# A change to a kernel

A Trainium2 kernel in raw Bass. Each change is traced through the code before it is run; then its result is given, and at the end why.

## The inputs

From the reference program:

~~~python
kernel_name = 'mk_xattn_ffn_d1_seqx_r2_d386d2'
~~~

The reference program's inputs, by name, type and shape:

~~~text
x: float32 [1, 4096, 512]
ctx_2048: float32 [1, 3202, 1024]
mask_BxS2_if0: int32 [1, 3202]
L0_xattn_W_in: float32 [512, 512]
L0_xattn_b_in: float32 [512]
L0_xattn_g_res: float32 [512]
L0_xattn_g_init: float32 [1024]
L0_ffn_w1: float32 [512, 2048]
L0_ffn_b1: float32 [2048]
L0_ffn_w2: float32 [2048, 512]
L0_ffn_b2: float32 [512]
~~~

## The kernel

This version passes the check below. Parts that the changes do not touch are left out, as marked.

~~~python
import math
from contextlib import ExitStack
import concourse.bass as bass
from concourse import mybir
ALU = mybir.AluOpType
ACT = mybir.ActivationFunctionType
F32 = mybir.dt.float32
F32R = mybir.dt.float32r
BF16 = mybir.dt.bfloat16
I32 = mybir.dt.int32
U32 = mybir.dt.uint32
P = 128
S, D, HID = 4096, 512, 2048
CTX, DG = 3202, 1024
TI = 4
GR = P * TI
NG = S // GR
NT = S // P
K = D // P
M = HID // P
XR = 16
SR = 4
R = 4
# ... lines 24 to 27 left out
NA = 2
STEP = BLK - HIST
# ... lines 30 to 32 left out
STORED = 16
MJ = 26
WCH = 8
WC = 2048
# ... lines 37 to 41 left out
B_COEF = math.exp(-0.001)
CREDIT = 2
ONE = 1
def wait_apart(engine, sem, value):
    engine.wait_ge(sem, value)
    engine.nop(nofuse=True)
# ... lines 48 to 61 left out
def xattn_ffn(nc, x, ctx, mask, w_in, b_in, g_res, g_init, w1, b1, w2, b2, out):
# ... lines 63 to 70 left out
    table = nc.dram_tensor("scan_table", [NB * STEP, D], F32, kind="Internal").ap()
    es = ExitStack()
    with es:
        def sb(name, shape, dt=F32):
            return es.enter_context(nc.sbuf_tensor(name, shape, dt))
# ... lines 76 to 78 left out
        KB = 1024
        SLAB = HEAD + (16 + 8 + 8 + 8 + 2 + 8 + 8 + 8 + 4) * KB
        slab = sb("slab", [P, SLAB // 4])
# ... lines 82 to 94 left out
        xt_hi = place("xt_hi", [P, K, GR], F32R, 8 * KB)
        xt_lo = place("xt_lo", [P, K, GR], F32R, 8 * KB)
        win_hi = place("win_hi", [P, K, D], F32R, offset=w_lo_at + 6 * WC * 4)
        win_lo = place("win_lo", [P, K, D], F32R, offset=w_lo_at + 7 * WC * 4)
# ... lines 99 to 107 left out
        cl = place("cl", [P, R, D], F32, 8 * KB)
# ... lines 109 to 112 left out
        oh_p = place("oh_p", [P, MJ, P], BF16, offset=w_hi_at + 5 * WC * 4)
        win_raw = place("win_raw", [P, K, D], F32, offset=w_hi_at + 4 * WC * 4)
        early_at = [x_next_at]
        def early(name, shape, dt=F32):
            t = place(name, shape, dt, offset=early_at[0])
            n = 2 if dt == BF16 else 4
            for v in shape[1:]:
                n *= v
            early_at[0] += -(-n // 32) * 32
            assert early_at[0] <= x_next_at + 8 * KB
            return t
        oh_q = early("oh_q", [P, MJ, NT], BF16)
        ch_all = place("ch_all", [P, R, D], F32, offset=x_cur_at)
        cl_next = place("cl_next", [P, R, D], F32, offset=w_lo_at + 5 * WC * 4)
        ch_next = place("ch_next", [P, R, D], F32, offset=w_hi_at)
        def xa(t):
            return (xa_odd if t // 8 % 2 else xa_even)[:, t % 8, :]
        b_in_b = sb("b_in_b", [P, D])
        b2_b = sb("b2_b", [P, D])
        g_init_b = sb("g_init_b", [P, D])
        ident = sb("ident", [P, P])
        tri = early("tri", [P, P])
# ... lines 135 to 141 stand in the diff
        st_a = sb("st_a", [P, 2, 6])
        mv_a = sb("mv_a", [P, XR, 2])
        va_a = sb("va_a", [P, 2])
        ra = sb("ra", [P, XR])
        mr_a = sb("mr_a", [P, 2])
        na_bias = sb("na_bias", [P, XR])
        st_b = sb("st_b", [P, TI, 6])
        mv_b = sb("mv_b", [P, TI, 2])
        va_b = sb("va_b", [P, TI])
        rb = sb("rb", [P, TI])
        ss_h = sb("ss_h", [P, R])
        ss_l = sb("ss_l", [P, R])
        ss_h_next = sb("ss_h_next", [P, R])
        ss_l_next = sb("ss_l_next", [P, R])
        ss = sb("ss", [P, R])
        rc = sb("rc", [P, R])
        mask_i = early("mask_i", [P, MJ], I32)
        part_i = early("part_i", [P, 3, MJ], I32)
        part_f = early("part_f", [P, 3, MJ])
        cum_f = early("cum_f", [P, 3, MJ])
        one_row = early("one_row", [P, MJ])
        cum_i = early("cum_i", [P, 3, MJ], I32)
        ia = early("ia", [P, MJ], I32)
        ib = early("ib", [P, MJ], I32)
# ... lines 166 to 173 stand in the diff
        plug_f = early("plug_f", [P, NG, TI])
        plug = sb("plug", [P, NT], I32)
        idx = sb("idx", [P, TI], I32)
        def bank(name):
# ... lines 178 to 180 left out
        acc = [bank(f"acc{i}") for i in range(TI)]
        first_bank = [t_bank[0], t_bank[1], acc[2]]
        p_bank = [acc[0], acc[1], h_bank[1]]
# ... lines 184 to 188 left out
        x1_stored = [sem(f"x1_stored{i}") for i in range(SR)]
# ... lines 190 to 196 left out
        table_stored = sem("table_stored")
# ... lines 198 to 204 left out
        onehots = sem("onehots")
# ... lines 206 to 229 left out
        rc_ready = sem("rc_ready")
        scaled = sem("scaled")
# ... lines 232 to 234 left out
        g_scaled = sem("g_scaled")
# ... lines 236 to 243 left out
        pool_self = sem("pool_self")
# ... lines 245 to 248 left out
        def _(sp):
            sp.dma_start(xa(0), x_v[0, :, 0, :]).then_inc(xa_loaded[0], 16)
            for i in range(2):
                c = slice(i * D // 2, (i + 1) * D // 2)
                sp.dma_start(win_raw[:, :, c], win_v[:, :, c]).then_inc(win_loaded[i], 16)
            wait_apart(sp, mask_cleared, 1)
            full = CTX // MJ
            sp.dma_start(mask_i[0:full, :], mask_v[0:full * MJ].rearrange("(p j) -> p j", j=MJ)).then_inc(mask_loaded, 16)
            sp.dma_start(mask_i[full:full + 1, 0:CTX - full * MJ],
                         mask_v[full * MJ:CTX].rearrange("(p j) -> p j", p=1)).then_inc(mask_loaded, 16)
            def load_tile(t):
                sp.dma_start(xa(t), x_v[t // TI, :, t % TI, :]).then_inc(xa_loaded[t % XR], 16)
            def load_first_rows(dst, cols, loaded):
                p = ZEROS // R
                n = R - ZEROS % R
                sp.dma_start(dst[p:p + 1, R - n:R, :], ctx_v[0:n, cols].rearrange("(p j) d -> p j d", p=1))\
                    .then_inc(loaded, 16)
                sp.dma_start(dst[p + 1:P, :, :], ctx_v[n:BLK - ZEROS, cols].rearrange("(p j) d -> p j d", j=R))\
                    .then_inc(loaded, 16)
            def block_rows(b):
                return ctx_v[bass.ds(block_start(b), BLK), :].rearrange("(p j) d -> p j d", j=R)
            def load_low_half(b):
                sp.dma_start(cl[:], block_rows(b)[:, :, 0:D]).then_inc(cl_loaded, 16)
            def load_high_half(b, j):
                wait_apart(sp, sq_done, R * b + j - 1)
                sp.dma_start(ch[:, j % 2, :], block_rows(b)[:, j, D:DG]).then_inc(ch_loaded[j % 2], 16)
            def store_block(b, src):
                wait_apart(sp, block_ready, b + 1)
                sp.dma_start(table[bass.ds(STEP * b, STEP), :].rearrange("(p j) d -> p j d", j=R),
                             src[HP:P, :, :]).then_inc(table_stored, 16)
            def load_w1(q):
                c = slice(q * D, (q + 1) * D)
                sp.dma_start(w_raw[:, 0:K, c], w1_v[:, :, c]).then_inc(w1_loaded[q], 16)
            def load_w2(c):
                sp.dma_start(w_raw[:, 4 + c, :].rearrange("p (m n) -> p m n", m=4), w2_v[c, :, :, :])\
                    .then_inc(w2_loaded[c], 16)
            def store_x1(t):
                wait_apart(sp, acc_read, t + 1)
                sp.dma_start(x1_dram[t // TI, :, t % TI, :], xa(t)).then_inc(x1_stored[t % SR], 16)
            def wait_x1(t):
                wait_apart(sp, x1_stored[t % SR], 16 * (t // SR + 1))
            sp.sem_inc(table_stored, STORED)
            for t in range(1, 8):
                load_tile(t)
            wait_apart(sp, zeroed, 2)
            load_first_rows(ch_all, slice(D, DG), ch_all_loaded)
            load_tile(8)
            load_first_rows(cl, slice(0, D), cl_loaded)
            load_tile(9)
            sp.dma_start(ch_next[:], block_rows(1)[:, :, D:DG]).then_inc(ch_next_loaded, 16)
            sp.dma_start(cl_next[:], block_rows(1)[:, :, 0:D]).then_inc(cl_next_loaded, 16)
            for t in range(NT):
                if t > 0:
                    store_x1(t - 1)
                if t + 10 < NT:
# ... lines 304 to 333 stand in the diff
            def group(g, scan, more, prep):
                if scan:
                    b = NA + g
                    load_high_half(b, 2)
                    load_high_half(b, 3)
                if prep:
                    wait_apart(sp, x_cur_ready, g + 1)
                    sp.dma_start(x_next[:], x1_dram[g + 1, :, :, :]).then_inc(x_next_loaded, 16)
                if scan:
                    store_block(b, cl)
                if more:
                    wait_apart(sp, table_stored, STORED + 16 * (NA + g + 1))
                    load_high_half(NA + g + 1, 0)
                    load_high_half(NA + g + 1, 1)
                    load_low_half(NA + g + 1)
                for i in range(TI):
                    wait_apart(sp, acc_read, NT + TI * g + i + 1)
                    sp.dma_start(out_v[g, :, i, :], x_cur[:, i, :]).then_inc(out_stored, 16)
            with sp.Fori(0, NB - NA - 1) as g:
                group(g, True, True, True)
            group(NB - NA - 1, True, False, True)
            with sp.Fori(NB - NA, NG - 1) as g:
                group(g, False, False, True)
            group(NG - 1, False, False, False)
            wait_apart(sp, out_stored, 16 * TI * NG)
            wait_apart(sp, table_stored, STORED + 16 * NB)
        @block.gpsimd
        def _(pool):
            own = Tally(pool_self)
            def step(ins):
                wait_apart(pool, pool_self, own.inc(ins))
# ... lines 365 to 374 left out
            pool.iota(iota_p[:], [[1, P]], base=0, channel_multiplier=0,
                      allow_small_or_imprecise_dtypes=True).then_inc(consts_made, 1)
            pool.memset(neg_half[:], -0.5).then_inc(pool_self, 1)
            own.n += 1
            def band_part(q):
                step(pool.affine_select(out=band[:], in_=band[:], compare_op=ALU.not_equal, fill=A ** (R * q),
                                        base=q + 1, pattern=[[-1, P]], channel_multiplier=1))
            def scales(t0, n):
                u = slice(t0 % XR, t0 % XR + n)
                wait_apart(pool, mv_a_ready, t0 + n)
                step(pool.tensor_scalar(va_a[:, 0:n], mv_a[:, u, 1], 1.0 + RMS_EPS, LN_EPS * RMS_EPS, ALU.mult, ALU.add))
                step(pool.tensor_tensor(ra[:, u], va_a[:, 0:n], neg_half[:, 0:n], ALU.pow))
                step(pool.tensor_tensor(mr_a[:, 0:n], mv_a[:, u, 0], ra[:, u], ALU.mult))
                pool.tensor_scalar(na_bias[:, u], mr_a[:, 0:n], -1.0, 1.0, ALU.mult, ALU.mult).then_inc(ra_ready, n)
            def low_w1(q, k, high_ready):
                pool.wait_ge(w_hi_done, high_ready)
                r = slice(q * D, (q + 1) * D)
                pool.tensor_tensor(w_lo[:, k, r], w_raw[:, k, r], w_hi[:, k, r].bitcast(F32),
                                   ALU.subtract).then_inc(w1_ready, 1)
            def low_w2(c, q, high_ready):
                pool.wait_ge(w_hi_done, high_ready)
                r = slice(q * D, (q + 1) * D)
                pool.tensor_tensor(w_lo[:, 4 + c, r], w_raw[:, 4 + c, r], w_hi[:, 4 + c, r].bitcast(F32),
                                   ALU.subtract).then_inc(w2_ready, 1)
            def context_scale(b, sum_h, sum_l):
                pool.wait_ge(sq_done, R * b + R)
                step(pool.tensor_tensor(ss[:], sum_h[:], sum_l[:], ALU.add))
                step(pool.tensor_scalar(ss[:], ss[:], 1.0 / DG, RMS_EPS, ALU.mult, ALU.add))
                step(pool.tensor_tensor(rc[:], ss[:], neg_half[:], ALU.pow))
                pool.tensor_scalar(rc[:], rc[:], B_COEF, 1.0, ALU.mult, ALU.mult).then_inc(rc_ready, 1)
            def times_g_init(b, j, rows):
                pool.wait_ge(sq_done, R * b + j + 1)
                pool.tensor_tensor(rows[:, j, :], rows[:, j, :], g_init_b[:], ALU.mult).then_inc(g_scaled, 1)
            def gather_indices(g):
                step(pool.tensor_copy(idx[:], plug[:, bass.ds(TI * g, TI)]))
            def add_bias(i):
                step(pool.tensor_tensor(x_next[:, i, :], x_next[:, i, :], b_in_b[:], ALU.add))
            def add_context(g, i, blocks):
                rows = table[0:STEP * blocks, :]
                pool.indirect_dma_start(x_next[:, i, :], None, rows, bass.IndirectOffsetOnAxis(
                    ap=idx[:, i:i + 1].bitcast(U32), axis=0), compute_op=ALU.add).then_inc(gathered[i], 16)
            def group_scale(g):
                wait_apart(pool, mv_b_ready, TI * (g + 1))
                step(pool.tensor_scalar(va_b[:], mv_b[:, :, 1], LN_EPS, 1.0, ALU.add, ALU.mult))
# ... lines 419 to 434 stand in the diff
                    times_g_init(0, t - 5, cl)
                if t == 8:
                    context_scale(0, ss_h, ss_l)
                if 9 <= t <= 12:
# ... lines 439 to 468 stand in the diff
                    context_scale(NA + g, ss_h, ss_l)
                pool.wait_ge(n_b_ready, TI * (g + 1))
                if not isinstance(g, int) or g > 0:
                    pool.wait_ge(out_stored, 16 * TI * g)
# ... lines 473 to 479 stand in the diff
                if prep:
                    gather_indices(g + 1)
                    pool.wait_ge(x_next_loaded, 16 * (g + 2))
                    for i in range(TI):
                        add_bias(i)
                if first:
                    for q in range(4):
                        low_w2(2, q, 6)
                if prep:
                    blocks = NA + g + 1 if scan else NB
                    wait_apart(pool, table_stored, STORED + 16 * blocks)
                    for i in range(TI):
                        add_context(g + 1, i, blocks)
                    group_scale(g + 1)
            for g in range(NB - NA):
                group(g, True, True)
            with pool.Fori(NB - NA, NG - 1) as g:
                own.looped(g, NB - NA, 1 + TI + 1)
                group(g, False, True)
            own.left(NG - 1 - (NB - NA))
            group(NG - 1, False, False)
        @block.scalar
        def _(act):
# ... lines 503 to 506 left out
            def load_w1(q):
                c = slice(q * D, (q + 1) * D)
                act.dma_start(w_raw[:, 0:K, c], w1_v[:, :, c]).then_inc(w1_loaded[q], 16)
# ... lines 510 to 512 left out
            def high_w1(q):
                c = slice(q * D, (q + 1) * D)
                act.wait_ge(w1_loaded[q], 16)
                act.activation(w_hi[:, 0:K, c], w_raw[:, 0:K, c], ACT.Copy).then_inc(w_hi_done, 1)
            def high_w2(c):
                act.wait_ge(w2_loaded[c], 16)
                act.activation(w_hi[:, 4 + c, :], w_raw[:, 4 + c, :], ACT.Copy).then_inc(w_hi_done, 1)
# ... lines 520 to 522 left out
            def tile_norm(t):
# ... lines 524 to 527 left out
                act.activation(n_rows[:, t % TI, :], xa(t), ACT.Identity, bias=na_bias[:, u:u + 1],
                               scale=ra[:, u:u + 1]).then_inc(n_ready, 1)
            def tile_high(t):
                act.wait_ge(t_done, t + 1)
                if t >= HB:
                    act.wait_ge(h_used, t - HB + 1)
                act.activation(h_hi[:, t % HB, :], first_bank[t % 3][:], ACT.Copy).then_inc(t_hi, 1)
            def squares(j, high, rows, sum_h, sum_l):
                v = own.inc(act.activation(high, high, ACT.Square, accum_out=sum_h[:, j:j + 1]))
                act.wait_ge(act_self, v)
                act.activation(high, rows[:, j, :], ACT.Square, accum_out=sum_l[:, j:j + 1]).then_inc(sq_done, 1)
            def scale_rows(b, rows, js):
                if 0 in js:
                    act.wait_ge(rc_ready, b + 1)
                for j in js:
                    act.wait_ge(g_scaled, R * b + j + 1)
                    act.activation(rows[:, j, :], rows[:, j, :], ACT.Copy, scale=rc[:, j:j + 1]).then_inc(scaled, 1)
            def transposed_high(g, i):
                act.wait_ge(t_done, NT + TI * g + i + 1)
                act.activation(xt_hi[:, :, i * P:(i + 1) * P], t_bank[i % 2][:].rearrange("p (k r) -> p k r", k=K),
                               ACT.Copy).then_inc(t_hi, 1)
            tile_norm(0)
            act.wait_ge(g_res_loaded, 16)
            for k in range(K):
                act.wait_ge(win_t, k + 1)
                act.activation(win_hi[:, k, :], acc[k][:], ACT.Copy, scale=g_res_c[:, k:k + 1]).then_inc(win_hi_done, 1)
            tile_high(0)
            tile_norm(1)
            for v, src in ((g_init_b, g_init[0:D]), (b_in_b, b_in), (b2_b, b2)):
                act.dma_start(v[:], src.rearrange("(a n) -> a n", a=1).to_broadcast([P, D])).then_inc(small_loaded, 16)
            act.dma_start(b1_c[:], b1.rearrange("(m p) -> p m", p=P),
                          allow_slow_non_contiguous=True).then_inc(small_loaded, 16)
            tile_high(1)
            tile_norm(2)
            for t in range(NT):
                if t + 2 < NT:
# ... lines 564 to 575 stand in the diff
                        act.wait_ge(cl_loaded, 32)
                    squares(t - 5, ch_all[:, t - 5, :], cl, ss_h, ss_l)
                if 9 <= t <= 12:
                    if t == 9:
# ... lines 580 to 597 stand in the diff
                    transposed_high(0, 0)
                    transposed_high(0, 1)
                if t == 31:
                    transposed_high(0, 2)
                    transposed_high(0, 3)
            act.wait_ge(small_loaded, 16 * 4)
            def group(g, scan, prep):
                first = isinstance(g, int) and g == 0
                for m in range(M):
                    act.wait_ge(ffn1_done, M * g + m + 1)
                    if prep and m == M - 1:
                        transposed_high(g + 1, 0)
                        transposed_high(g + 1, 1)
                    act.wait_ge(h_used, NT + M * g + m - HB + 1)
# ... lines 612 to 620 stand in the diff
                            squares(j, ch[:, j % 2, :], cl, ss_h, ss_l)
                    if scan and m == 4:
                        scale_rows(NA + g, cl, range(R))
                    if first:
                        if m == 5:
                            high_w1(2)
                        if m == 7:
                            for j in range(SR):
                                act.wait_ge(x1_stored[j], 16 * NT // SR)
                            high_w2(2)
                        if m == 8:
                            high_w1(3)
                        if m == 10:
                            high_w2(3)
# ... lines 635 to 638 left out
            with act.Fori(1, NB - NA) as g:
                own.looped(g, 1, R)
                group(g, True, True)
            own.left(NB - NA - 1)
            with act.Fori(NB - NA, NG - 1) as g:
# ... lines 644 to 646 left out
        def _(pe):
            pe.wait_ge(consts_made, 4)
            for k in range(K):
                pe.wait_ge(win_loaded[k // 2], 16)
                for c in range(K):
                    ins = nc.tensor.transpose(acc[k][:, c * P:(c + 1) * P], win_raw[:, c, k * P:(k + 1) * P], ident[:])
                ins.then_inc(win_t, 1)
            def transpose_first(t):
                pe.wait_ge(n_ready, t + 1)
                if t >= 3:
                    pe.wait_ge(t_lo, t - 2)
                elif t == 2:
                    pe.wait_ge(win_lo_done, K)
                for k in range(K):
                    ins = nc.tensor.transpose(first_bank[t % 3][:, k * P:(k + 1) * P],
                                              n_rows[:, t % TI, k * P:(k + 1) * P], ident[:])
                ins.then_inc(t_done, 1)
            def split_product(dst, a_hi, a_lo, b_hi, b_lo, first, final):
                nc.tensor.matmul(dst, a_hi, b_hi, start=first, stop=False)
                nc.tensor.matmul(dst, a_hi, b_lo, start=False, stop=False)
                return nc.tensor.matmul(dst, a_lo, b_hi, start=False, stop=final)
            def project(t):
                pe.wait_ge(t_lo, t + 1)
                if t >= 3:
                    pe.wait_ge(acc_read, t - 2)
                for k in range(K):
                    c = slice(k * P, (k + 1) * P)
                    if t == 0:
                        pe.wait_ge(win_hi_done, k + 1)
                        pe.wait_ge(win_lo_done, k + 1)
                    ins = split_product(p_bank[t % 3][:], h_hi[:, t % HB, c], h_lo[:, t % HB, c],
                                        win_hi[:, k, :], win_lo[:, k, :], k == 0, k == K - 1)
                ins.then_inc(h_used, 1)
            def carry(b, rows, dst):
                pe.wait_ge(l3_ready, b + 1)
                nc.tensor.matmul(dst, band[:], rows[:, R - 1, :], start=True, stop=True).then_inc(carried, 1)
# ... lines 683 to 685 left out
            def count_positions():
                pe.wait_ge(onehots, 3)
                for j in range(MJ):
                    ins = nc.tensor.matmul(h_bank[0][:, 0:NT], oh_p[:, j, :], oh_q[:, j, :], start=(j == 0), stop=(j == MJ - 1))
                ins.then_inc(counted, 1)
            def count_before():
                pe.wait_ge(cnt_ready, 1)
                nc.tensor.matmul(h_bank[0][:, 64:64 + NG], tri[:], row_tot[:], start=True, stop=True)
                nc.tensor.matmul(h_bank[0][:, 96:96 + NG], ones[:], row_tot[:], start=True, stop=True).then_inc(cnt_summed, 1)
            def transpose_second(g, i):
                pe.wait_ge(n_b_ready, TI * g + i + 1)
                pe.wait_ge(t_lo, NT + TI * g + i - 1)
                for k in range(K):
                    ins = nc.tensor.transpose(t_bank[i % 2][:, k * P:(k + 1) * P], n_rows[:, i, k * P:(k + 1) * P], ident[:])
# ... lines 700 to 708 stand in the diff
                    mask_totals()
# ... lines 710 to 720 stand in the diff
                    transpose_second(0, 1)
                if t == 31:
                    transpose_second(0, 2)
                    transpose_second(0, 3)
                project(t)
            pe.wait_ge(acc_read, NT - 2)
            pe.wait_ge(block_ready, NA)
            def ffn1(g, m):
# ... lines 729 to 734 left out
                if m == 0:
                    pe.wait_ge(t_hi, NT + TI * (g + 1))
                    pe.wait_ge(t_lo, NT + TI * (g + 1))
                for k in range(K):
                    c = slice(m * P, (m + 1) * P)
                    ins = split_product(h_bank[m % 2][:], w_hi[:, k, c], w_lo[:, k, c], xt_hi[:, k, :], xt_lo[:, k, :],
                                        k == 0, k == K - 1)
                ins.then_inc(ffn1_done, 1)
            def ffn2(g, m):
                pe.wait_ge(h_split, ONE + M * g + m + 1)
                if m == 0:
                    pe.wait_ge(acc_read, NT + TI * g)
# ... lines 747 to 751 left out
                for i in range(TI):
                    s = slice(i * P, (i + 1) * P)
                    ins = split_product(acc[i][:], h_hi[:, m % HB, s], h_lo[:, m % HB, s], w_hi[:, c, r], w_lo[:, c, r],
# ... lines 755 to 758 left out
            def group(g, scan, prep):
                for m in range(M):
# ... lines 761 to 766 left out
                    if scan and m == 6:
                        carry(NA + g, cl, t_bank[0][:])
# ... lines 769 to 773 left out
            with pe.Fori(0, NB - NA) as g:
# ... lines 775 to 779 left out
        def _(dve):
            own = Tally(dve_self)
            def step(ins):
                dve.wait_ge(dve_self, own.inc(ins))
# ... lines 784 to 786 left out
            def tile_stats(t):
                dve.wait_ge(xa_loaded[t % XR], 16 * (t // XR) + 16)
                wait_apart(dve, dve_self, own.inc(dve.bn_stats(st_a[:, t % 2, :], xa(t))))
                dve.bn_aggr(mv_a[:, t % XR, :], st_a[:, t % 2, :]).then_inc(mv_a_ready, 1)
# ... lines 791 to 797 left out
            def scan_row(b, rows, j):
                if j == 1:
                    dve.wait_ge(scaled, R * b + R)
                ins = dve.scalar_tensor_tensor(rows[:, j, :], rows[:, j - 1, :], A, rows[:, j, :], ALU.mult, ALU.add)
                if j == R - 1:
                    ins.then_inc(l3_ready, 1)
                else:
                    step(ins)
            def add_carry(b, carry, rows, js):
                if 0 in js:
                    dve.wait_ge(carried, b + 1)
                for j in js:
                    ins = dve.scalar_tensor_tensor(rows[:, j, :], carry, A ** (j + 1), rows[:, j, :], ALU.mult, ALU.add)
                if R - 1 in js:
                    ins.then_inc(block_ready, 1)
            def bits(out_, in_, a, op0, b=None, op1=None):
                if op1 is None:
                    step(dve.tensor_scalar(out_, in_, a, None, op0))
                else:
                    step(dve.tensor_scalar(out_, in_, a, b, op0, op1))
            def mask_parts():
# ... lines 819 to 822 left out
                step(dve.tensor_copy(part_f[:], part_i[:]))
                for v in range(3):
                    step(dve.tensor_tensor_scan(cum_f[:, v, :], one_row[:], part_f[:, v, :], 0.0, ALU.mult, ALU.add))
                dve.tensor_copy(part_f[:, :, 0], cum_f[:, :, MJ - 1]).then_inc(tot_ready, 1)
            def mask_positions():
                dve.wait_ge(tot_summed, 1)
                step(dve.tensor_tensor(cum_f[:], cum_f[:], h_bank[0][:, 64:67].unsqueeze(2).to_broadcast([P, 3, MJ]), ALU.add))
                step(dve.tensor_copy(cum_i[:], cum_f[:]))
            def mask_carries():
                bits(ia[:], cum_i[:, 0, :], 11, ALU.logical_shift_right)
                step(dve.tensor_tensor(ib[:], cum_f[:, 1, :], ia[:], ALU.add))
                bits(ia[:], ib[:], 11, ALU.logical_shift_right)
                step(dve.tensor_tensor(ic[:], cum_f[:, 2, :], ia[:], ALU.add))
# ... lines 836 to 838 left out
                step(dve.tensor_tensor(ia[:], cum_i[:, 0, :], cum_i[:, 1, :], ALU.bitwise_or))
                step(dve.tensor_tensor(ia[:], ia[:], cum_i[:, 2, :], ALU.bitwise_or))
            def mask_places():
                step(dve.tensor_copy(fa[:], ia[:]))
                step(dve.tensor_scalar(fa[:], fa[:], -1.0, None, ALU.add))
                step(dve.tensor_scalar(fb[:], fa[:], 0.0, float(S), ALU.is_lt, ALU.mult))
# ... lines 845 to 851 stand in the diff
                bits(ic[:], ia[:], TI - 1, ALU.bitwise_and)
                step(dve.tensor_tensor(ib[:], ib[:], ic[:], ALU.bitwise_or))
                step(dve.tensor_copy(pos_q[:], ib[:]))
# ... lines 855 to 864 stand in the diff
                    dve.wait_ge(win_hi_done, k + 1)
                    dve.scalar_tensor_tensor(win_lo[:, k, :], acc[k][:], g_res_c[:, k:k + 1], win_hi[:, k, :].bitcast(F32),
                                             ALU.mult, ALU.subtract).then_inc(win_lo_done, 1)
            def count_rows():
                dve.wait_ge(counted, 1)
                step(dve.tensor_scalar(cnt[:].rearrange("p g i -> p (g i)"), h_bank[0][:, 0:NT], 1.0, None, ALU.min))
                for i in range(1, TI):
                    step(dve.tensor_tensor(cnt[:, :, i], cnt[:, :, i], cnt[:, :, i - 1], ALU.add))
                dve.tensor_copy(row_tot[:], cnt[:, :, TI - 1]).then_inc(cnt_ready, 1)
            def finish_plug():
                dve.wait_ge(cnt_summed, 1)
                step(dve.tensor_copy(grp[:], h_bank[0][:, 96:96 + NG]))
                step(dve.tensor_tensor_scan(fa[:, 0:NG], one_row[:, 0:NG], grp[:], -1.0, ALU.mult, ALU.add))
                step(dve.tensor_tensor(fa[:, 0:NG], fa[:, 0:NG], grp[:], ALU.subtract))
                step(dve.tensor_tensor(fa[:, 0:NG], fa[:, 0:NG], h_bank[0][:, 64:64 + NG], ALU.add))
                step(dve.tensor_tensor(plug_f[:], cnt[:], fa[:, 0:NG].unsqueeze(2).to_broadcast([P, NG, TI]), ALU.add))
                dve.tensor_scalar(plug[:], plug_f[:].rearrange("p g i -> p (g i)"), 0.0, float(OFF), ALU.max, ALU.add).then_inc(plug_ready, 1)
# ... lines 882 to 886 left out
            def second_norm(g, i):
                dve.wait_ge(mv_b_ready, TI * (g + 1))
                dve.wait_ge(rb_ready, g + 1)
                if isinstance(g, int) and g == 0:
                    dve.wait_ge(t_done, NT - TI + i + 1)
                else:
                    dve.wait_ge(t_done, NT + TI * g)
                dve.tensor_scalar(n_rows[:, i, :], x_next[:, i, :], mv_b[:, i, 0:1], rb[:, i:i + 1],
                                  ALU.subtract, ALU.mult).then_inc(n_b_ready, 1)
            def transposed_low(g, i):
                dve.wait_ge(t_hi, NT + TI * g + i + 1)
                dve.tensor_tensor(xt_lo[:, :, i * P:(i + 1) * P], t_bank[i % 2][:].rearrange("p (k r) -> p k r", k=K),
                                  xt_hi[:, :, i * P:(i + 1) * P].bitcast(F32), ALU.subtract).then_inc(t_lo, 1)
# ... lines 900 to 908 stand in the diff
            tile_stats(5)
            for t in range(NT):
                if t > 0:
# ... lines 912 to 918 stand in the diff
                if t == 5:
                    mask_carries()
                if t == 6:
                    mask_places()
                if t == 7:
                    mask_rows()
                if t == 8:
                    one_hots_q()
                if t == 9:
# ... lines 928 to 953 stand in the diff
                if t == 29:
                    for i in range(TI):
                        second_norm(0, i)
                if t == 30:
# ... lines 958 to 962 left out
            tile_add(NT - 1)
            def group(g, scan, prep):
                first = isinstance(g, int) and g == 0
                for m in range(M):
# ... lines 967 to 970 left out
                    dve.wait_ge(h_used, NT + M * g + m - HB + 1)
                    dve.tensor_tensor(h_lo[:, m % HB, :], g_f32[:], h_hi[:, m % HB, :].bitcast(F32),
                                      ALU.subtract).then_inc(h_split, 1)
                    if scan and m == 5:
                        for j in range(1, R):
                            scan_row(NA + g, cl, j)
                    if scan and m == 7:
                        add_carry(NA + g, t_bank[0][:], cl, range(R))
                    if first and m == 10:
                        dve.wait_ge(w_hi_done, 7)
                        for k in range(K):
# ... lines 982 to 984 left out
                    if first and m == 11:
# ... lines 986 to 1000 left out
                for i in range(TI):
                    if i < TI - 1:
                        dve.wait_ge(acc_done, (TI - 1) * g + i + 1)
                    else:
                        dve.wait_ge(h_used, NT + M * (g + 1))
                    dve.tensor_tensor(x_cur[:, i, :], acc[i][:], x_cur[:, i, :], ALU.add).then_inc(acc_read, 1)
            group(0, True, True)
            with dve.Fori(1, NB - NA) as g:
# ... lines 1009 to 1036 left out
~~~

## The check

Each version is built for the chip and then run in the instruction-level simulator with its race detector on. The run must end, and the outputs must be finite and agree with the reference within bounds. A version can fail by a data race, a semaphore race, a deadlock, NaN or inf, wrong values, a read of memory that it has not written, or a refusal by the build. The simulator fills memory that was never written with NaN and refuses most reads of bytes that still belong to an earlier tile. The race detector takes semaphore waits and drains, with what follows from them, as order. Queue order serves between TensorE's matmuls and transposes, except in the row-tile case below; on another engine it does not order a compute instruction's write after an earlier compute instruction's read, whatever the distance. It also counts as data races, when nothing orders them, two engines on one PSUM bank and 32-partition quadrant, reads included; two matmuls from different row tiles of one tiling mode into one bank and quadrant; and two Pool instructions in which different Q7 cores both read or both write the same 16 partitions, the cores being counted from each operand's start partition. A wait on an engine's compute instruction covers its earlier compute instructions. Most reads of SBUF or PSUM bytes last written under another tensor's name are refused, padding included.

## Change 1, to the kernel above

~~~diff
--- before.py
+++ after.py
@@ -135,7 +135,6 @@
         ones = early("ones", [P, P])
         band = sb("band", [P, P])
         iota_p = early("iota_p", [P, P])
-        iota_b = early("iota_b", [P, P], BF16)
         b1_c = sb("b1_c", [P, M])
         g_res_c = sb("g_res_c", [P, K])
         neg_half = sb("neg_half", [P, TI])
@@ -166,8 +165,8 @@
         ic = early("ic", [P, MJ], I32)
         fa = early("fa", [P, MJ])
         fb = early("fb", [P, MJ])
-        pos_p = early("pos_p", [P, MJ], BF16)
-        pos_q = early("pos_q", [P, MJ], BF16)
+        pos_p = early("pos_p", [P, MJ])
+        pos_q = early("pos_q", [P, MJ])
         cnt = early("cnt", [P, NG, TI])
         row_tot = early("row_tot", [P, NG])
         grp = early("grp", [P, NG])
@@ -304,30 +303,30 @@
                     if t + 10 >= XR:
                         wait_x1(t + 10 - XR)
                     load_tile(t + 10)
-                if t == 16:
-                    store_block(0, cl)
-                if t == 18:
+                if t == 17:
                     wait_apart(sp, plug_ready, 1)
                     for j in range(TI):
                         wait_x1(j)
                     sp.dma_start(x_next[:], x1_dram[0, :, :, :]).then_inc(x_next_loaded, 16)
-                if t == 20:
+                if t == 18:
+                    store_block(0, cl)
+                if t == 22:
+                    store_block(1, cl_next)
+                if t == 23:
                     wait_apart(sp, table_stored, STORED + 16)
                     load_low_half(NA)
-                if t == 21:
-                    store_block(1, cl_next)
-                if t == 22:
+                if t == 24:
                     load_high_half(NA, 0)
                     load_high_half(NA, 1)
                 if t == 26:
+                    load_w1(1)
+                if t == 29:
                     wait_apart(sp, table_stored, STORED + 16 * 2)
                     load_w2(1)
-                if t == 28:
-                    load_w1(2)
-                if t == 30:
-                    load_w1(3)
             store_x1(NT - 1)
+            load_w1(2)
             load_w2(2)
+            load_w1(3)
             load_w2(3)
             for t in range(NT - SR, NT):
                 wait_x1(t)
@@ -419,16 +418,13 @@
                 pool.tensor_tensor(rb[:], va_b[:], neg_half[:], ALU.pow).then_inc(rb_ready, 1)
             pool.memset(cl[:], 0.0).then_inc(zeroed, 1)
             pool.memset(ch_all[:], 0.0).then_inc(zeroed, 1)
-            scales(0, 1)
-            scales(1, 1)
-            scales(2, 2)
+            for t in range(4):
+                scales(t, 1)
             for q in range(HP):
                 band_part(q)
             pool.sem_inc(consts_made, 1)
             scales(4, 2)
             for t in range(NT):
-                if t % 2 == 0 and t + 6 < NT:
-                    scales(t + 6, 2)
                 if t == 5:
                     pool.wait_ge(small_loaded, 16 * 4)
                 if 5 <= t <= 8:
@@ -439,30 +435,30 @@
                     times_g_init(1, t - 9, cl_next)
                 if t == 12:
                     context_scale(1, ss_h_next, ss_l_next)
-                if t in (13, 14):
-                    for k in (0, 1):
-                        low_w1(0, 2 * (t - 13) + k, 1)
-                if t in (16, 17):
-                    for q in (0, 1):
-                        low_w2(0, 2 * (t - 16) + q, 2)
-                if t == 19:
+                if t == 18:
                     pool.wait_ge(plug_ready, 1)
                     gather_indices(0)
                     pool.wait_ge(x_next_loaded, 16)
-                if t in (20, 21):
-                    add_bias(2 * (t - 20))
-                    add_bias(2 * (t - 20) + 1)
-                if t == 23:
-                    wait_apart(pool, table_stored, STORED + 16 * 2)
-                    for i in range(TI):
-                        add_context(0, i, 2)
-                if t in (26, 27):
-                    for k in (0, 1):
-                        low_w1(1, 2 * (t - 26) + k, 3)
+                if t in (19, 20):
+                    add_bias(2 * (t - 19))
+                    add_bias(2 * (t - 19) + 1)
+                if t % 2 == 0 and t + 6 < NT:
+                    scales(t + 6, 2)
+            wait_apart(pool, table_stored, STORED + 16 * 2)
+            for i in range(TI):
+                add_context(0, i, 2)
+            for k in range(K):
+                low_w1(0, k, 1)
             group_scale(0)
             for q in range(4):
-                low_w2(1, q, 4)
+                low_w2(0, q, 2)
             def group(g, scan, prep):
+                first = isinstance(g, int) and g == 0
+                if first:
+                    for k in range(K):
+                        low_w1(1, k, 3)
+                    for q in range(4):
+                        low_w2(1, q, 4)
                 if scan:
                     for j in range(R):
                         times_g_init(NA + g, j, cl)
@@ -473,7 +469,6 @@
                 for i in range(TI):
                     ins = pool.tensor_tensor(x_cur[:, i, :], x_next[:, i, :], b2_b[:], ALU.add)
                 ins.then_inc(x_cur_ready, 1)
-                first = isinstance(g, int) and g == 0
                 if first:
                     for k in range(K):
                         low_w1(2, k, 5)
@@ -564,12 +559,10 @@
                     tile_high(t + 2)
                 if t + 3 < NT:
                     tile_norm(t + 3)
-                if t == 8:
+                if t == 16:
                     load_w1(0)
-                if t == 11:
+                if t == 19:
                     load_w2(0)
-                if t == 15:
-                    load_w1(1)
                 if 5 <= t <= 8:
                     if t == 5:
                         act.wait_ge(ch_all_loaded, 32)
@@ -580,18 +573,14 @@
                         act.wait_ge(ch_next_loaded, 16)
                         act.wait_ge(cl_next_loaded, 16)
                     squares(t - 9, ch_next[:, t - 9, :], cl_next, ss_h_next, ss_l_next)
-                if t in (10, 11):
-                    scale_rows(0, cl, (2 * (t - 10), 2 * (t - 10) + 1))
-                if t == 13:
+                if t in (11, 12):
+                    scale_rows(0, cl, (2 * (t - 11), 2 * (t - 11) + 1))
+                if t in (15, 16):
+                    scale_rows(1, cl_next, (2 * (t - 15), 2 * (t - 15) + 1))
+                if t == 23:
                     high_w1(0)
-                if t in (14, 15):
-                    scale_rows(1, cl_next, (2 * (t - 14), 2 * (t - 14) + 1))
-                if t == 16:
+                if t == 26:
                     high_w2(0)
-                if t == 20:
-                    high_w1(1)
-                if t == 29:
-                    high_w2(1)
                 if t == 30:
                     for j in range(SR):
                         act.wait_ge(x1_stored[j], 16 * 24 // SR)
@@ -612,9 +601,13 @@
                     act.activation(h_hi[:, m % HB, :], h_bank[m % 2][:], ACT.Gelu, bias=b1_c[:, m:m + 1])
                     act.wait_ge(h_split, ONE + M * g + m)
                     act.activation(g_f32[:], h_bank[m % 2][:], ACT.Gelu, bias=b1_c[:, m:m + 1]).then_inc(gelu_done, 1)
-                    if scan and m <= 2:
+                    if first and m == 0:
+                        high_w1(1)
+                    if first and m == 1:
+                        high_w2(1)
+                    if scan and first <= m <= 2 + first:
                         b = NA + g
-                        for j in ((0, 1), (2,), (3,))[m]:
+                        for j in ((0, 1), (2,), (3,))[m - first]:
                             act.wait_ge(ch_loaded[j % 2], 16 * (2 * g + j // 2 + 1))
                             if j == 0:
                                 act.wait_ge(cl_loaded, 16 * (b + 1))
@@ -700,9 +693,10 @@
                 ins.then_inc(t_done, 1)
             transpose_first(0)
             transpose_first(1)
-            project(0)
-            transpose_first(2)
-            for t in range(1, NT):
+            for t in range(3):
+                project(t)
+                transpose_first(t + 2)
+            for t in range(3, NT):
                 if t + 2 < NT:
                     transpose_first(t + 2)
                 if t == 3:
@@ -710,11 +704,11 @@
                 if t == 12:
                     count_positions()
                 if t == 14:
+                    count_before()
+                if t == 15:
                     pe.wait_ge(consts_made, 5)
                     carry(0, cl, acc[3][:])
-                if t == 15:
-                    count_before()
-                if t == 18:
+                if t == 20:
                     carry(1, cl_next, acc[3][:])
                 if t == 30:
                     transpose_second(0, 0)
@@ -845,7 +839,6 @@
                 step(dve.tensor_tensor(fa[:], fa[:], fb[:], ALU.add))
                 step(dve.tensor_scalar(ia[:], fa[:], -1.0, float(S), ALU.max, ALU.min))
             def mask_rows():
-                step(dve.tensor_copy(iota_b[:], iota_p[:]))
                 bits(ib[:], ia[:], 2, ALU.arith_shift_right, P - 1, ALU.bitwise_and)
                 step(dve.tensor_copy(pos_p[:], ib[:]))
                 bits(ib[:], ia[:], 9, ALU.arith_shift_right, 2, ALU.logical_shift_left)
@@ -855,10 +848,10 @@
             def one_hots_p(j0, j1):
                 n = j1 - j0
                 dve.tensor_tensor(oh_p[:, j0:j1, :], pos_p[:, j0:j1].unsqueeze(2).to_broadcast([P, n, P]),
-                                  iota_b[:].unsqueeze(1).to_broadcast([P, n, P]), ALU.is_equal).then_inc(onehots, 1)
+                                  iota_p[:].unsqueeze(1).to_broadcast([P, n, P]), ALU.is_equal).then_inc(onehots, 1)
             def one_hots_q():
                 dve.tensor_tensor(oh_q[:], pos_q[:].unsqueeze(2).to_broadcast([P, MJ, NT]),
-                                  iota_b[:, 0:NT].unsqueeze(1).to_broadcast([P, MJ, NT]), ALU.is_equal).then_inc(onehots, 1)
+                                  iota_p[:, 0:NT].unsqueeze(1).to_broadcast([P, MJ, NT]), ALU.is_equal).then_inc(onehots, 1)
             def low_w_in(ks):
                 dve.wait_ge(g_res_loaded, 16)
                 for k in ks:
@@ -900,9 +893,9 @@
             tile_stats(0)
             tile_stats(1)
             low_w_in((0, 1))
+            tile_stats(2)
             tile_low(0)
             low_w_in((2, 3))
-            tile_stats(2)
             tile_stats(3)
             tile_low(1)
             tile_stats(4)
@@ -912,7 +905,7 @@
                     tile_add(t - 1)
                 if t + 2 < NT:
                     tile_low(t + 2)
-                if t == 1:
+                if t == 2:
                     mask_parts()
                 if t == 4:
                     mask_positions()
@@ -928,26 +921,32 @@
                     one_hots_p(0, MJ // 2)
                 if t == 10:
                     one_hots_p(MJ // 2, MJ)
-                if t == 12:
+                if t == 13:
                     scan_row(0, cl, 1)
                     scan_row(0, cl, 2)
-                if t == 13:
+                    count_rows()
+                if t == 14:
                     scan_row(0, cl, 3)
-                    count_rows()
                 if t == 15:
-                    add_carry(0, acc[3][:], cl, range(R))
+                    finish_plug()
                 if t == 16:
+                    add_carry(0, acc[3][:], cl, (0, 1))
+                if t == 17:
+                    add_carry(0, acc[3][:], cl, (2, 3))
+                if t == 18:
                     scan_row(1, cl_next, 1)
                     scan_row(1, cl_next, 2)
-                    finish_plug()
-                if t == 17:
+                if t == 19:
                     scan_row(1, cl_next, 3)
-                if t == 19:
-                    add_carry(1, acc[3][:], cl_next, (0, 1))
-                if t == 20:
-                    add_carry(1, acc[3][:], cl_next, (2, 3))
-                if t + 6 < NT:
+                if t == 21:
+                    add_carry(1, acc[3][:], cl_next, range(R))
+                if t < 23:
                     tile_stats(t + 6)
+                if t == 23:
+                    tile_stats(29)
+                    tile_stats(30)
+                if t == 24:
+                    tile_stats(31)
                 if t == 28:
                     for i in range(TI):
                         second_stats(0, i)
~~~

### Trace

**Step 1. Hunks in order.**
- `iota_b` removed. `pos_p` and `pos_q` become fp32 in the `early` area over `x_next`.
- SP: the `x_next` load moves to t=17, `store_block(0)` to 18, `store_block(1)` to 22. The `STORED + 16` wait with `load_low_half(NA)` moves to 23, the high halves to 24, `load_w1(1)` to SP t=26, and `load_w2(1)` to 29. w1(2) and w1(3) follow the loop.
- Pool: four single `scales`, and `scales(t+6,2)` at the end of an iteration. Indices move to t=18, biases to 19 and 20, and the gathers and low w1(0), w2(0) to after the loop. The low parts of w1(1), w2(1) open group 0.
- ACT: loads at 16 and 19; `scale_rows` at 11/12 and 15/16; highs at 23 and 26. w1(1), w2(1) go to group 0, m=0 and 1, and the first group's squares shift by one m.
- PE: the prologue is reordered, `count_before` moves to 14, and the carries to 15 and 20 (acc[3]).
- DVE: `low_w_in`/stats order, `mask_parts` at 2, the one-hots read `iota_p`, scans, carries, count and plug are moved, and stats 29 to 31 come early.

**Step 2. Early area and dtypes.** Removing `iota_b` frees 256 bytes. Each `pos` grows from 64 to 128 padded bytes, +128 in all, so the assert has more room. The one-hot compare now takes fp32 inputs and writes bf16 0/1; every value is a small integer. `iota_p` is written by `pool.iota` under its own name, and it was already read on DVE by the removed copy, at an earlier point (t=7, now t=8 to 10). No printed line still names `iota_b`; the left-out lines cannot be checked for it.

**Step 3. Does the `x_next` load at SP t=17 overwrite live early buffers?** It waits `plug_ready`, incremented by the last DVE instruction of `finish_plug`. That function waited `cnt_summed`, so PE has finished with `tri`, `ones`, `row_tot` and, before them, `oh_q`. DVE's own readers precede the increment. The SP wait closes this.

**Step 4. PE prologue.** New order: p0, tf2, p1, tf3, p2, tf4, then t=3 with tf5. p1 needs `t_lo` 2, from `tile_low(1)` before the DVE loop, which needs `tile_high(1)` after tf1. tf3 needs `n_ready` 4, from ACT t=0, which needs the four Pool scales. Those need `mv_a_ready` 4, from `tile_stats(3)`. DVE reaches it after `tile_low(0)` and `low_w_in((2, 3))`, whose high parts ACT makes after only `tile_norm(0)`. tf2 writes acc[2] after `win_lo_done` K. p2 needs `tile_low(2)` at DVE t=0, from tf2. No cycle. `mask_totals` at PE t=3 follows `mask_parts` at DVE t=2, and `mask_positions` at DVE t=4 follows it.

**Step 5. Late `scales` on Pool.** Could `context_scale(0)` at Pool t=8 starve ACT? It needs `sq_done` 4, from ACT t=8, which first runs `tile_norm(11)`, served by `scales(10,2)` at Pool t=4. `context_scale(1)` at t=12 needs ACT t=12 with `tile_norm(15)`, served at Pool t=8. Pool t=18 waits `plug_ready` (DVE t=15), then `x_next_loaded`, whose SP issue waits `acc_read` 17 at DVE t=17. ACT needs norms up to 18 for that; `scales(18,2)` ran at Pool t=12. The last call is `scales(30,2)` at t=24, needing `mv_a_ready` 32, reached at DVE t=24. xa(31) is loaded at SP t=21. `mr_a` reuse is covered by the next `step`'s wait. All of these complete.

**Step 6. Statistics buffers.** At t=23, `tile_stats(30)` rewrites `st_a[:, 0]`, last read by the aggregation of 28. The waited `bn_stats` of 29 is later than that read on DVE, so the write is ordered.

**Step 7. Scans and acc[3].** `scan_row(0,1)` at DVE t=13 waits `scaled` 4, from ACT t=11/12. `count_rows` waits `counted` from PE t=12. `count_before` at PE t=14 overwrites h_bank[0] after `cnt_ready`, which follows the DVE read. l3 of block 0 comes at DVE t=14 and the carry at PE t=15. Additions follow at DVE t=16 and 17, only the second incrementing `block_ready`. Is acc[3] free for the second carry at PE t=20? It waits `l3_ready` 2, made at DVE t=19 after both additions, so those reads are covered. `add_carry(1)` at DVE t=21 waits `carried` 2. h_bank[0] and acc[3] are not projection banks.

**Step 8. `table_stored`.** SP issues `store_block(0, cl)` at 18 and `store_block(1, cl_next)` at 22; only at 23 does it do `wait_apart(sp, table_stored, STORED + 16)` before loading over `cl`. Before, the wait preceded the second store. Can store 1's partial increments help meet 32? The DMA page of the Trainium skill says completion is not FIFO per issuing engine and that two DMAs in flight on one semaphore can satisfy a wait early. As a chip rule this is a real weakness: no printed wait proves store 0 complete before store 1 is issued.

What would the checker make of it? An identical shape is `wait_x1`: at SP t=6, stores 0 to 5 are issued, `x1_stored[0]` carries stores 0 and 4, and the wait is for 16 with store 4 already issued. That shape runs throughout a passing version, on the same SP queue and with the same four-iteration gap. This does not prove legality, but it is evidence that the detector accepts it. The suspicion stays open as the main risk. In data terms, four tiles separate the stores, so store 0 will very likely have landed.

**Step 9. Weights.** `cl_next` occupies slot 5 of `w_lo`; where `w_raw` lies is left out, but `load_w2(1)` waits `STORED + 16 * 2`, and Pool waits the same before writing `w_lo`. Both stores are then complete, and no third is issued before group 0, so that count is exact. `ch_next` lies in `w_hi` slot 0. `high_w1(0)` at ACT t=23 follows the `rc_ready` 2 wait, which covers `sq_done` 8. `high_w2(1)` over `oh_p` is now far later than `counted`. `load_w2(2)` and `load_w2(3)`, for the slots of `win_hi` and `win_lo`, still follow `store_x1(NT - 1)`, hence `acc_read` NT.

**Step 10. Group 0.** `w_hi_done` order: w1(0)=1, w2(0)=2, w1(1)=3, w2(1)=4, w1(2)=5, w2(2)=6, w1(3)=7, w2(3)=8. Pool's thresholds 1 to 6 and DVE's 7 agree. Pool starts group 0 waiting for 3 and 4, from ACT m=0 and 1. Those need ffn1 of m=0 and 1, whose low part was made before the group. Squares now run at m=1, 2, 3, index `m - first` = 0, 1, 2. SP's `load_high_half(2, 2)` waits `sq_done` 9 and (2, 3) waits 10, both from m=1. `scale_rows` at m=4 needs Pool's g_init products after square 12, at m=3. DVE m=5 and PE m=6 come later. In the looped groups `first` is False, so m=0..2 is unchanged. Pool's loop tally stays 1 + TI + 1.

**Step 11. Gathers.** `add_context` after the Pool loop needs store 1 (SP t=22). `low_w1(0)` needs ACT t=23, and `group_scale(0)` needs DVE t=28. DVE t=29 then waits `rb_ready`. None of these Pool items waits on a later DVE item, so this drains.

**Step 12. Weighing.** Banks, overlays, counts and cross-engine waits hold in the printed lines. The riskiest new access is the `cl` reload at SP t=23, guarded by the `STORED + 16` wait with the second store already issued. A semaphore-race report there is the leading failure, but the `wait_x1` pattern makes it less likely than not. Forecast: the version should pass.

Verdict before the run: it passes the check (chance of passing: 70 in 100).

### Result

The version failed with a data race.

~~~text
RaceCondition: Single-core race (core 0)
WRITE(rc) without proper synchronization with prior op READ(rc) which is Activation instruction #60, but this WRITE is only synchronized with Activation instructions through #59.
Prior Instruction I-1435 : ACT Activation wait:S[g_scaled]>=3 out=[dt.float32@cl_62_set+1024:[[2048, 128], [1, 512]]] in=[dt.float32@cl_62_set+1024:[[2048, 128], [1, 512]], 0, dt.float32@rc_set+2:[[4, 128], [1, 1]], 0] func=ActivationFunctionType.Copy  update:S[scaled]++1
Current Instruction I-733 :  PL TensorTensor out=[dt.float32@rc_set:[[4, 128], [1, 4]]] in=[dt.float32@ss_set:[[4, 128], [1, 4]], dt.float32@neg_half_set:[[4, 128], [1, 4]]] op=AluOpType.pow  update:S[pool_self]++1
~~~

## Trying a fix

The write is Pool's `pow` into `rc` (I-733, in `context_scale(1)`); the unfinished read is ACT's `scale_rows` of `cl` row 2 (I-1435, #60, waiting `g_scaled` 3). Pool waits only `sq_done` 8, from ACT t=12, so ACT is known through #59. Formerly block 0 was scaled at t=10 and 11, before that square. `if t in (11, 12):` puts rows 2 and 3 behind it. Pool must wait for `scaled` R, which keeps the new schedule; later blocks' squares still follow the previous scaling. A related slip: store 1 moved ahead of the `STORED + 16` wait that had preceded it. Per the Trainium skill's DMA page, two DMAs in flight on one semaphore can satisfy a wait early, so that wait goes before store 1.

~~~diff
--- before.py
+++ after.py
@@ -312,7 +312,7 @@
                     store_block(0, cl)
                 if t == 22:
+                    wait_apart(sp, table_stored, STORED + 16)
                     store_block(1, cl_next)
                 if t == 23:
-                    wait_apart(sp, table_stored, STORED + 16)
                     load_low_half(NA)
                 if t == 24:
@@ -435,4 +435,5 @@
                     times_g_init(1, t - 9, cl_next)
                 if t == 12:
+                    pool.wait_ge(scaled, R)
                     context_scale(1, ss_h_next, ss_l_next)
                 if t == 18:
~~~

All four reads of `rc` for block 0 precede `scaled` 4, so the `pow` is ordered. ACT reaches them with `rc_ready` 1 and the scales Pool made by t=8, so the new wait closes no cycle, and block 1's increments follow it through `rc_ready` 2. Store 0 is issued at t=18, so the moved wait can end. The remaining risk is a second fault in the many moved accesses or in left-out lines; a pass is more likely. Chance of passing: 80 in 100.

The patched version failed with a semaphore race.

~~~text
SemaphoreRace: Activation (I-1556) waits for semaphore $122 x1_stored1 >= 96, which can be met by SP (I-253) (incremented it to 96) and also by SP (I-277) (incremented it to 112): on hardware the wait may pass after either.
~~~

### A second try, on top of the first

The `rc` race is gone; a fault it hid now shows. ACT at t=30 waits `16 * 24 // SR` = 96 on `x1_stored1`, for the stores of tiles 1, 5, 9, 13, 17 and 21. I-277, to 112, is then tile 25's store, issued at SP t=26 with no wait for tile 21's store. The last `wait_x1` in the loop, at t=21, covers tile 15. Formerly `high_w2(1)` at ACT t=29 waited a load issued on SP at t=26 behind stores 21 and 25; change 1 moved that high part into group 0, which likely removed the covering order. Tiles 22 and 26, and 23 and 27, have the same shape. Each store must follow its predecessor on the same semaphore, so SP waits for tile t-5 before `store_x1(t - 1)`; the moved work stays.

~~~diff
--- before.py
+++ after.py
@@ -298,4 +298,6 @@
             sp.dma_start(cl_next[:], block_rows(1)[:, :, 0:D]).then_inc(cl_next_loaded, 16)
             for t in range(NT):
+                if t > SR:
+                    wait_x1(t - 1 - SR)
                 if t > 0:
                     store_x1(t - 1)
~~~

Before each store only its predecessors have been issued on that semaphore, so each new count is exact. Tile 25's increment now follows tile 21's, which makes ACT's 96 safe; the same holds for the other three semaphores and the later stores. SP waits only for stores already issued, so no cycle arises. What remains is another fault in group 0, where the w1(1) and w2(1) work and the squares were moved, or an order that rested on left-out lines. Chance of passing: 77 in 100.

The patched version passed the check.

The run confirms that all three edits together pass in the simulator (not on a chip). They cure both reported races and give up some overlap of stores; the table hunk was not tested alone. "Each store must follow its predecessor" is too strong: order after ACT's wait would also serve. For ACT's 96 alone, the new waits at t=25 to 28 are enough. Tile 31's store, after the loop, gets no new wait, harmlessly: SP waited for tile 23's store at t=28, and the later printed `x1_stored` waits count every store. The role of `high_w2(1)` remains unproven.

## Why change 1 failed

By the check's text, a wait on an engine's compute instruction covers its earlier compute instructions, so of ACT's compute the last square vouches only for what was issued before it. The old iterations put every read of block 0's scale there. On a chip the fault is real: the Trainium skill's overview page says that engines run in parallel unless a semaphore separates them, so rows 2 and 3 could take the raw power or block 1's scale (not run).

The second fault has another rule, that of a wait for at least a count. An increment that the wait did not count is safe when it is ordered after the wait, or after the increments that the wait counted. It races when it is ordered after neither and the wait can be met by it in place of a counted one, as here. Being issued later on SP is not enough: a DMA's packets may be spread over engines, and nothing is ordered across them. Increments of two stores could then mix in one count.

The trace in hindsight. Step 5 asked of `context_scale(1)` only whether it could starve ACT. Step 7 noted `scaled` 4 "from ACT t=11/12". Neither put the readers of `rc` beside its second writer. Step 12 said that the cross-engine waits hold in the printed lines, which is false for `rc` and for ACT's wait on `x1_stored1` at t=30. A slip without effect is in step 1: the statistics of tile 29 do not come early, but stay at t=23.

Step 8 rightly saw that no printed wait proves store 0 complete before store 1 is issued. It discounted this because the `wait_x1` shape passed and the data would "very likely" have landed. The second message shows how weak that evidence was: a semaphore race was reported on one of those very semaphores, at ACT's wait. That the shape passed in one schedule does not carry over to another. Steps 9 and 10 followed the moved highs by slot and by count, and did not ask whether a later ACT wait had relied on them for order. The patched version has the `STORED + 16` wait before `store_block(1, cl_next)` again. Whether the checker would have reported the table stores without it is not run.

To carry over. When a consumer of a small shared buffer is moved to a later iteration, find the semaphore value that lets the next writer overwrite the buffer. Check that every read still comes before that increment, position inside the iteration included, or make the writer wait for the reads themselves. When a wait is moved, ask also which later waits relied on it to keep their counts exact.
